# A change to a kernel

A Trainium2 kernel in raw Bass. Each change is traced through the code before it is run; then its result is given, and at the end why.

## The inputs

From the reference program:

~~~python
kernel_name = 'mk_gnn_preln_d2_gnn_r8_11ff59'
~~~

The reference program's inputs, by name, type and shape:

~~~text
x: float32 [12500, 128]
src: int32 [200000]
dst: int32 [200000]
L0_gnn_Wq: float32 [128, 128]
L0_gnn_bq: float32 [128]
L0_gnn_Wk: float32 [128, 128]
L0_gnn_bk: float32 [128]
L0_gnn_Wv: float32 [128, 128]
L0_gnn_bv: float32 [128]
L0_gnn_Wo: float32 [128, 128]
L0_gnn_bo: float32 [128]
L0_gnn_g1: float32 [128]
L0_gnn_b1: float32 [128]
L0_gnn_g2: float32 [128]
L0_gnn_b2: float32 [128]
L0_gnn_W1: float32 [128, 512]
L0_gnn_bf1: float32 [512]
L0_gnn_W2: float32 [512, 128]
L0_gnn_bf2: float32 [128]
L1_gnn_eps: float32 [1]
L1_gnn_W1: float32 [128, 128]
L1_gnn_b1: float32 [128]
L1_gnn_W2: float32 [128, 128]
L1_gnn_b2: float32 [128]
~~~

## The kernel

This version passes the check below. Parts that the changes do not touch are left out, as marked.

~~~python
import concourse.bass as bass
from concourse import mybir
from contextlib import ExitStack
F32 = mybir.dt.float32
I32 = mybir.dt.int32
ALU = mybir.AluOpType
ACT = mybir.ActivationFunctionType
AX = mybir.AxisListType
P = 128
N = 12500
E = 200000
HID = 128
NH = 8
HD = HID // NH
# ... lines 15 to 17 left out
NODE_COLS = -(-N // P)
# ... lines 19 to 21 left out
GN = P * G
LASTG = NODE_COLS // G - 1
# ... lines 24 to 33 left out
B = 16
BATCHES = -(-E // (P * B))
STEPS = B * BATCHES
# ... lines 37 to 39 left out
BPAIRS = BATCHES // 2
# ... lines 41 to 46 left out
RW = SW + NH
# ... lines 48 to 50 left out
SCALE = 1.0 / HD ** 0.5
# ... lines 52 to 63 left out
assert NODE_COLS % (2 * G) == 0 and 0 < LAST_EVEN < LAST_P < P and LAST_J and BATCHES % 2 == 0 and STEPS % SAMPLE == 0
class Carve:
# ... lines 66 to 78 left out
    def two(self, *shape):
        return [self.take(*shape) for _ in range(2)]
def spread(ap, n):
    return ap.unsqueeze(2).to_broadcast([ap.shape[0], ap.shape[1], n])
# ... lines 83 to 89 left out
def build(nc, a, out):
    ctx = ExitStack()
    with ctx:
        def sb(name, shape, dt=F32):
            return ctx.enter_context(nc.sbuf_tensor(name, shape, dt))
        def sem(name):
            return ctx.enter_context(nc.semaphore(name))
# ... lines 97 to 110 left out
        def by_group(tab, g):
            return tab[bass.ds(g * GN, GN), :].rearrange("(p j) f -> p j f", j=G)
        def last_parts(tab):
            rows = tab[LASTG * GN:N, :]
            whole = rows[0:LAST_P * G, :].rearrange("(p j) f -> p j f", j=G)
            return (((0, LAST_EVEN), G, whole[0:LAST_EVEN]), ((LAST_EVEN, LAST_P), G, whole[LAST_EVEN:LAST_P]),
                    ((LAST_P, LAST_P + 1), LAST_J, rows[LAST_P * G:LAST_N, :].rearrange("(p j) f -> p j f", p=1)))
# ... lines 118 to 121 left out
        keep = sb("keep", [P, STEPS + B])
# ... lines 123 to 125 left out
        earlier = sb("earlier", [P, P])
# ... lines 127 to 156 left out
        ps = ctx.enter_context(nc.psum_tensor("ps", [P, 8, 512], F32))
        def two_banks(b):
            flat = ps[:, b:b + 2, :].rearrange("p a b -> p (a b)")
            return flat[:, 0:GW], [flat[:, j * HID:(j + 1) * HID] for j in range(G)]
# ... lines 161 to 165 left out
        def column(ap, m):
            return ap[:, bass.ds(m, 1), :].rearrange("p a f -> p (a f)")
# ... lines 168 to 184 left out
        def norm_scale(dve, ln, n, rstd, nmr):
# ... lines 186 to 189 left out
            nc.vector.scalar_tensor_tensor(nmr, ln.mean_var[:, :, 0], -1.0, rstd, ALU.mult, ALU.mult)\
# ... lines 191 to 209 left out
        h0_b = cA.two(G, HID)
# ... lines 211 to 213 left out
        qkv_b = cA.two(G, 3 * HID)
# ... lines 215 to 232 left out
        starts_ge = cA.two(G, P)
# ... lines 234 to 236 left out
        look = cA.two(G, SAMPLE)
# ... lines 238 to 256 left out
        sums = cS.two(NODE_COLS)
# ... lines 258 to 281 left out
        shift_ps, starts_s = sem("shift_ps"), sem("starts_s")
        turns = sem("turns")
        h0_set, hn_set = sem("h0_set"), sem("hn_set")
        hn_T = sem("hn_T")
        hnT_set = sem("hnT_set")
        qkv_ps = sem("qkv_ps")
        kv_set = sem("kv_set")
        qk_s, scores_s = sem("qk_s"), sem("scores_s")
        q_set = sem("q_set")
        kv_stored = sem2("kv_stored")
        last_set = sem("last_set")
        last_io = sem("last_io")
        place = sem("place")
        patch_in = sem("patch_in")
# ... lines 296 to 301 stand in the diff
        masked = cB.take(NH, P)
        weight = cB.take(NH, P)
        weightT = cB.take(NH, P)
        stb = cB.two(B, RW)
        assert cB.at == KV_AT
        kvb = cB.two(B, 2 * HID)
        zrun = cB.two(NH * CW)
        keepz = cB.two(NH * CW)
# ... lines 310 to 316 stand in the diff
        patch_top = cB.take(NH)
        patch_low = cB.take(2, NH)
        patch_w = cB.take(2, NH)
        patch_add = cB.take(SW)
        q_now = ps[:, 0:4, :].rearrange("p a (b f) -> p (a b) f", f=HID)
        weighed = ps[:, 4:8, :].rearrange("p a (b f) -> p (a b) f", f=HID)
        probs = ps[:, 3, 2 * HID:2 * HID + NH * CW]
        score = ps[:, 4, 0:NH * CW].rearrange("p (h t) -> p h t", h=NH)
        run_max = ps[:, 4, 2 * HID:2 * HID + NH * CW]
        probs_h = probs.rearrange("p (h t) -> p h t", h=NH)
        edge_ready = sem("edge_ready")
        idx_set = sem("idx_set")
        gates_set = sem("gates_set")
# ... lines 330 to 335 stand in the diff
        state_s = sem("state_s")
        chunk_s = sem("chunk_s")
        chunk_ps, chunk_act = sem("chunk_ps"), sem("chunk_act")
        patch_io, patch_done = sem("patch_io"), sem("patch_done")
        cC = Carve(arena)
        sg = cC.two(G, RW)
        beside = Carve(arena)
        beside.at = cB.at
        xg = beside.two(G, HID)
        vg = beside.two(G, HID)
        qg = cC.two(G, HID)
        top_c = cC.two(G, NH)
        low_c = cC.two(2, G * NH)
        w_c = cC.two(2, G * NH)
        rden = cC.two(G, NH)
        xT = cC.two(GW)
        gT = cC.two(FC, GW)
        xb = cC.two(G, HID)
        hn2 = cC.take(G, HID)
        gelu_load = cC.take(1)
        h2b = cC.two(G, HID)
        lnC = [Norm(f"lnC{t}", cC) for t in range(2)]
        rstd2, nmr2 = cC.two(G), cC.two(G)
        rstd3, nmr3 = cC.two(G), cC.two(G)
        assert cC.at <= cB.at
        sum_idx = sem("sum_idx")
        sg_in, ng_in = sem2("sg_in"), sem2("ng_in")
        attend_s = sem("attend_s")
        low1_s, w_cs, num_s, agg_s = (sem(n) for n in ("low1_s", "w_cs", "num_s", "agg_s"))
        (aggT_ps, aggT_s, att_ps, x1_s, hn2_s, hnT2_ps, hnT2_s, ff1_ps, gelu_s, ff2_ps, xsum_s, xb_s, x2_s,
         h2_s) = (sem(n) for n in ("aggT_ps", "aggT_s", "att_ps", "x1_s", "hn2_s", "hnT2_ps", "hnT2_s",
                                   "ff1_ps", "gelu_s", "ff2_ps", "xsum_s", "xb_s", "x2_s", "h2_s"))
        h0_s = sem("h0_s")
# ... lines 369 to 378 stand in the diff
        cE = Carve(arena)
        cE.at = cD.at
        ng = cE.two(G, HID)
        hg = cE.two(G, HID)
        hT = cE.two(GW)
        rT = cE.two(GW)
        end_idx, eps_set = sem("end_idx"), sem("eps_set")
        nsum_in, h2_in = sem2("nsum_in"), sem2("h2_in")
        masked_s, h_s, hT_ps, hT_s, mlp1_ps, relu_s, mlp2_ps, xb2_s, out_s = (sem(n) for n in (
            "masked_s", "h_s", "hT_ps", "hT_s", "mlp1_ps", "relu_s", "mlp2_ps", "xb2_s", "out_s"))
        out_stored = sem("out_stored")
        LAST_DMAS = 3
        NG_DMAS = 2
        LAST = (BATCHES - 1) % 2
        BW = 16 * B
        GWAIT = 16 * G
        def settle(eng):
            eng.sem_inc(turns, 1)
        def last_batch(n):
            return isinstance(n, int) and n == BATCHES - 1
# ... lines 399 to 402 left out
        def _(sp):
# ... lines 404 to 420 left out
            def zero_fill(i, first):
                for k in range(2):
# ... lines 423 to 425 left out
                    sp.dma_start(q_edges[bass.ds((i * 2 + k) * P * B, P * B), :].rearrange("(p b) f -> p b f", b=B), zeros)\
                        .then_inc(q_zeroed[k], 16)
            repeat(sp, BPAIRS, zero_fill)
            for k in range(2):
                sp.wait_ge(q_zeroed[k], 16 * BPAIRS)
# ... lines 431 to 441 left out
            sp.dma_start(qb[0], q_rows[:, 0:B, :]).then_inc(q_in[0], 16)
            def store_b(n, k):
                sp.wait_ge(state_s, n + 1)
                settle(sp)
                sp.wait_ge(top_out, n + 1)
                settle(sp)
                sp.wait_ge(z_out, n + 1)
                settle(sp)
                sp.dma_start(by_step(states0)[:, bass.ds(n * B, B), :], stb[k]).then_inc(states_out[k], 16)
            def batch_b(i, first):
                for k in range(2):
                    n = i * 2 + k
                    if not last_batch(n):
                        if not (first and k == 0):
                            sp.wait_ge(q_filled, n)
                            settle(sp)
                        sp.dma_start(qb[1 - k], q_rows[:, bass.ds(n * B + B, B), :]).then_inc(q_in[1 - k], 16)
                    if not (first and k == 0):
                        store_b(n - 1, 1 - k)
            repeat(sp, BPAIRS, batch_b, tail=1)
# ... lines 462 to 476 left out
            store_b(BATCHES - 1, LAST)
# ... lines 478 to 483 left out
            def batch_d(i, first):
                for k in range(2):
# ... lines 486 to 488 left out
                    sp.dma_start(by_step(states1)[:, bass.ds(n * B, B), :], rows[k]).then_inc(sums_out[k], 16)
            repeat(sp, BPAIRS, batch_d)
            def store_out(i):
                sp.wait_ge(out_s, i * 2 + 2)
                settle(sp)
                sp.dma_start(out[bass.ds(i * 2 * GN, 2 * GN), :].rearrange("(g p j) f -> p g (j f)", p=P, j=G),
                             nodes[:, bass.ds(i * 2 * G, 2 * G), :].rearrange("p (g j) f -> p g (j f)", j=G))\
# ... lines 496 to 513 left out
        def _(pool):
# ... lines 515 to 534 left out
            nc.gpsimd.affine_select(out=ident[:], in_=ident[:], compare_op=ALU.not_equal, fill=1.0, base=0,
                                    pattern=[[-1, P]], channel_multiplier=1).then_inc(masks, 1)
            nc.gpsimd.affine_select(out=back_one, in_=back_one, compare_op=ALU.not_equal, fill=1.0, base=1,
                                    pattern=[[-1, P]], channel_multiplier=1).then_inc(masks, 1)
            nc.gpsimd.affine_select(out=wrap, in_=wrap, compare_op=ALU.not_equal, fill=1.0, base=1 - P,
                                    pattern=[[-1, P]], channel_multiplier=1).then_inc(masks, 1)
            nc.gpsimd.affine_select(out=earlier[:], in_=earlier[:], compare_op=ALU.is_gt, fill=0.0, base=0,
                                    pattern=[[-1, P]], channel_multiplier=1).then_inc(masks, 1)
            def sort_edges():
# ... lines 544 to 564 left out
                with pool.Fori(0, E // T) as i:
                    here = bass.ds(i * T, T)
# ... lines 567 to 572 left out
                    nc.gpsimd.tensor_copy(dst_cols[0:T, bass.ds(i, 1)], tile_dst[0:T, :]).then_inc(sort_s, 1)
# ... lines 574 to 580 left out
                    nc.gpsimd.tensor_tensor(same[0:T, 1, 0:T], same[0:T, 0, 0:T], earlier[0:T, 0:T], ALU.mult)\
# ... lines 582 to 590 left out
                    nc.gpsimd.tensor_tensor(rank_cols[0:T, bass.ds(i, 1)], tile_count[0:T, :], same[0:T, 1, 0:1], ALU.add)\
# ... lines 592 to 601 left out
                scan_step(nc.gpsimd.tensor_copy(sums[0], counts))
                now, shift = 0, 1
                while shift < NODE_COLS:
                    scan_step(nc.gpsimd.tensor_copy(sums[1 - now][:, 0:shift], sums[now][:, 0:shift]))
                    scan_step(nc.gpsimd.tensor_tensor(sums[1 - now][:, shift:NODE_COLS], sums[now][:, shift:NODE_COLS],
                                                      sums[now][:, 0:NODE_COLS - shift], ALU.add))
                    now, shift = 1 - now, shift * 2
                move(total_tab, sums[now][:, NODE_COLS - 1:NODE_COLS])
                move(totals, total_tab.rearrange("p o -> (p o)").partition_broadcast(P))
                scan_step(nc.gpsimd.tensor_tensor(totals, totals, earlier[:], ALU.mult))
                for half in HALVES:
                    scan_step(nc.gpsimd.tensor_tensor(totals[:, 0:half], totals[:, 0:half], totals[:, half:2 * half], ALU.add))
                scan_step(nc.gpsimd.tensor_tensor(counts, sums[now], counts, ALU.subtract))
                scan_step(nc.gpsimd.tensor_tensor(counts, counts, totals[:, 0:1].to_broadcast([P, NODE_COLS]), ALU.add))
                move(by_p, counts)
                with pool.Fori(0, E // T) as i:
                    pool.dma_start(tile_src[0:T, :], a["src"][bass.ds(i * T, T)].rearrange("(p o) -> p o", o=1))\
                        .then_inc(src_in, 16)
                    nc.gpsimd.tensor_copy(tile_dst[0:T, :], dst_cols[0:T, bass.ds(i, 1)]).then_inc(pos_s, 1)
# ... lines 621 to 626 left out
                    nc.gpsimd.tensor_tensor(tile_sum[0:T, :], tile_count[0:T, :], rank_cols[0:T, bass.ds(i, 1)], ALU.add)\
# ... lines 628 to 672 left out
            def scatter_q(g):
                pool.wait_ge(starts_s, g // 2 + 1)
                pool.wait_ge(q_set, g + 1)
                rows_zeroed = pool.value_load(need_i[P - 1:P, g:g + 1], min_val=1, max_val=BATCHES)
# ... lines 677 to 697 left out
            for b in range(B):
                gather(kvb[0][:, b, :], kv_tab, idx[0][:, b:b + 1], kv_in[0])
# ... lines 700 to 710 left out
            def batch_b(i, first):
                for k in range(2):
                    n = i * 2 + k
                    if first and k == 0:
                        continue
                    pool.wait_ge(idx_set, n + 1)
                    if not first:
                        pool.wait_ge(weighed_s, n - 1)
                    settle(pool)
                    for b in range(B):
                        gather(kvb[k][:, b, :], kv_tab, idx[k][:, b:b + 1], kv_in[k])
            repeat(pool, BPAIRS, batch_b)
            for k in range(2):
                pool.wait_ge(states_out[k], 16 * BPAIRS)
# ... lines 725 to 728 left out
            def add_x(g, k):
                pool.wait_ge(x1_s, g + 1)
                nc.gpsimd.tensor_tensor(xb[k], nodes[:, bass.ds(g * G, G), :], bf2[:].unsqueeze(1).to_broadcast([P, G, HID]), ALU.add)\
# ... lines 732 to 750 left out
            def batch_d(i, first):
                for k in range(2):
                    n = i * 2 + k
                    pool.wait_ge(idx1_set, n + 1)
# ... lines 755 to 757 left out
                    for b in range(B):
# ... lines 759 to 761 left out
                        gather(rows[k][:, b, :], h2_tab, idx[k][:, b:b + 1], rows_in[k])
            repeat(pool, BPAIRS, batch_d)
            for k in range(2):
                pool.wait_ge(sums_out[k], 16 * BPAIRS)
# ... lines 766 to 780 left out
        def _(act):
# ... lines 782 to 787 left out
            def relu0(g, k, added):
# ... lines 789 to 792 left out
                norm_act(h0_b[k], [column(nodes, g * G + j) for j in range(G)], ACT.Relu,
                         lambda j: rstd0[:, bass.ds(g * G + j, 1)], lambda j: nmr0[:, bass.ds(g * G + j, 1)])\
                    .then_inc(h0_set, 1)
            def keep_q(g, k):
# ... lines 797 to 800 left out
                nc.scalar.copy(q_ring[:, g % Q_RING, :, :], qkv_b[k][:, :, 0:HID]).then_inc(q_set, 1)
# ... lines 802 to 818 left out
                        keep_q(g - 1, 1 - k)
                        store_kv(g - 1, 1 - k)
            norm_root(act, lnA[0], 1)
            norm_root(act, lnA[0], 2)
            relu0(0, 0, None)
            for i in range(PAIRS):
                group_a(i, i == 0)
            keep_q(2 * PAIRS - 1, 1)
            store_kv(2 * PAIRS - 1, 1)
            act.wait_ge(last_set, 1)
            act.dma_start(last_tab[0:1, :], zeros[0:1, 0, 0:1].bitcast(I32)).then_inc(last_io, 16)
            act.dma_start(last_tab[1:NP + 1, :].rearrange("(g p j) o -> p g (j o)", p=P, j=G),
                          upto_i.rearrange("p (g j) -> p g j", j=G)).then_inc(last_io, 16)
            for k in range(2):
# ... lines 833 to 839 stand in the diff
                               pen[:, bass.ds(n * B, B)].unsqueeze(1).to_broadcast([P, NH, B])).then_inc(gates_set, 1)
            gates(0, 0)
# ... lines 842 to 850 stand in the diff
                    nc.scalar.copy(idx[k][:], src_all[:, bass.ds((n + 2) * B, B)]).then_inc(idx_set, 1)
                    act.wait_ge(dif_s, n + 1)
                    nc.scalar.activation(probs, dif.rearrange("p h t -> p (h t)"), ACT.Exp, scale=SCALE)\
                        .then_inc(probs_s, 1)
                    if not first:
                        act.wait_ge(states_out[k], i * 16)
                    nc.scalar.copy(stb[k][:, :, SW:RW].rearrange("p b h -> p h b"), top[:, :, 1:CW])\
                        .then_inc(top_out, 1)
# ... lines 859 to 864 stand in the diff
            act.wait_ge(chunk_ps, 2)
            nc.scalar.copy(weightT.rearrange("p h c -> p (h c)"), ps[:, 2:4, :].rearrange("p a b -> p (a b)"))\
                .then_inc(chunk_act, 1)
            act.wait_ge(chunk_s, 9)
            nc.scalar.activation(patch_w, patch_low, ACT.Exp, scale=SCALE).then_inc(chunk_act, 1)
            act.wait_ge(patch_io, 32)
            for k in range(2):
                nc.scalar.copy(idx[k][:], src_all[:, k * B:(k + 1) * B]).then_inc(idx1_set, 1)
            def norm2_T(g, k):
                act.wait_ge(hnT2_ps, g + 1)
                nc.scalar.activation(xT[k], two_banks(4 * k)[0], ACT.Identity, bias=cols[:, 3:4], scale=cols[:, 2:3])\
                    .then_inc(hnT2_s, 1)
            def norm3(g, k, start, stop, stored=None):
                if stored is not None:
# ... lines 879 to 899 left out
            def group_c(i, first):
                for k in range(2):
# ... lines 902 to 906 left out
                    nc.scalar.copy(xT[k], two_banks(4 * k)[0]).then_inc(aggT_s, 1)
# ... lines 908 to 914 left out
                    nc.scalar.activation(gelu_load, eps_t[:], ACT.Gelu)
                    if not first:
                        norm3(g - 2, k, 0, FIRST_COLUMNS, None if isinstance(i, int) and i == 1 else i * 16 - 16)
            loop_exp(0, 0)
            repeat(act, PAIRS, group_c, peel=2, tail=1)
            norm2_T(2 * PAIRS - 1, 1)
            gelus(2 * PAIRS - 1, 1, True)
            for k in range(2):
                norm_root(act, lnC[1], 2 * PAIRS - 1 + k)
                norm3(2 * PAIRS - 2 + k, k, 0, G, PAIRS * 16 - 16)
            act.wait_ge(sum_s, 1)
            def batch_d(i, first):
                for k in range(2):
                    n = i * 2 + k
# ... lines 929 to 936 stand in the diff
            nc.scalar.copy(sameT, ps[:, 0, 0:P]).then_inc(sameT_s, 1)
            def group_e(i, first):
                for k in range(2):
                    g = i * 2 + k
                    act.wait_ge(hT_ps, g + 1)
                    nc.scalar.copy(hT[k], two_banks(4 * k)[0]).then_inc(hT_s, 1)
                    act.wait_ge(mlp1_ps, g + 1)
                    nc.scalar.activation(rT[k].rearrange("p (h f) -> p h f", h=2), halves(4 * k + 2), ACT.Relu,
                                         bias=gb1[:]).then_inc(relu_s, 1)
            repeat(act, PAIRS, group_e)
        @block.tensor
        def _(pe):
            pe.wait_ge(order_s, ORDER_STEPS)
            nc.tensor.matmul(ps[:, 6, 0:1], ones[:], disorder_f, start=True, stop=True).then_inc(disorder_ps, 1)
# ... lines 951 to 960 left out
            def group_a(i, first):
                for k in range(2):
# ... lines 963 to 977 left out
                    for j in range(G):
# ... lines 979 to 982 left out
                        elif not (first and k == 0):
# ... lines 984 to 1004 left out
            pe.wait_ge(state_s, BATCHES)
            pe.wait_ge(z_out, BATCHES)
            for h in range(NH):
                nc.tensor.matmul(ps[:, 4, h * HD:(h + 1) * HD], weightT[:, h, :],
                                 stb[LAST][:, B - 1, h * HD:(h + 1) * HD], start=True, stop=True)
                done = nc.tensor.matmul(ps[:, 4, HID + h:HID + h + 1], weightT[:, h, :],
                                        stb[LAST][:, B - 1, HID + h:HID + h + 1], start=True, stop=True)
# ... lines 1012 to 1063 left out
            pe.wait_ge(sum_s, BATCHES + 1)
            nc.tensor.matmul(ps[:, 1, 0:HID], sameT, rows[LAST][:, B - 1, :], start=True, stop=True)\
                .then_inc(carry1_ps, 1)
            pe.wait_ge(row1_s, 1)
            def group_e(i, first):
                for k in range(2):
                    g = i * 2 + k
                    flat, tiles = two_banks(4 * k)
# ... lines 1072 to 1088 left out
        def _(dve):
# ... lines 1090 to 1104 left out
            step(nc.vector.tensor_tensor(step_back, ident[:], back_one, ALU.subtract))
# ... lines 1106 to 1113 left out
            look_step(nc.vector.tensor_tensor(keep[:, 1:STEPS], dst_f[:, 0:STEPS - 1], dst_f[:, 1:STEPS], ALU.is_gt))
            look_step(nc.vector.tensor_reduce(disorder_f, keep[:, 1:STEPS], AX.X, ALU.add))
# ... lines 1116 to 1124 left out
            step(nc.vector.tensor_scalar(first_less_j, first_less_j, -1.0, dst_f[:, 0:1], ALU.mult, ALU.add))
# ... lines 1126 to 1130 left out
            def last_edges(g, k, i):
                cols_g = bass.ds(g * G, G)
                dve.wait_ge(look_in[k], i * GWAIT + GWAIT)
                nc.vector.tensor_tensor(cmp3, look[k].bitcast(I32), spread(node_f[:, cols_g], SAMPLE), ALU.is_le)\
                    .then_inc(count_s, 1)
                dve.wait_ge(count_s, g * 2 + 1)
                nc.vector.tensor_reduce(cnt3, cmp3, AX.X, ALU.add).then_inc(count_s, 1)
                dve.wait_ge(count_s, g * 2 + 2)
                nc.vector.scalar_tensor_tensor(upto_f[:, cols_g], block_f[:, cols_g], float(SAMPLE), cnt3,
                                               ALU.mult, ALU.add).then_inc(last_s, 1)
            def place_starts(pair):
# ... lines 1142 to 1156 left out
                nc.vector.tensor_scalar(start_f[:, here], has_edges[:, here], -NOWHERE, NOWHERE, ALU.mult, ALU.add)\
# ... lines 1158 to 1174 left out
            def products(g, k):
                dve.wait_ge(kv_set, g * G + G)
                if g:
                    dve.wait_ge(scores_s, g)
                nc.vector.tensor_tensor(qk, qkv_b[k][:, :, 0:HID], qkv_b[k][:, :, HID:2 * HID], ALU.mult).then_inc(qk_s, 1)
            def loop_scores(g):
                dve.wait_ge(qk_s, g + 1)
                nc.vector.tensor_reduce(self_e[:, bass.ds(g * G, G), :], qk.rearrange("p j (h d) -> p j h d", d=HD), AX.X,
# ... lines 1183 to 1185 left out
            def scale0(g):
                cols_g = bass.ds(g * G, G)
                norm_scale(dve, lnA[0], g + 1, rstd0[:, cols_g], nmr0[:, cols_g])
            def group_a(i, first):
                for k in range(2):
                    g = i * 2 + k
                    cols_g = bass.ds(g * G, G)
                    nc.vector.tensor_tensor(starts_ge[k], row_node.unsqueeze(1).to_broadcast([P, G, P]),
                                            spread(first_less_j[:, cols_g], P), ALU.is_ge).then_inc(starts, 1)
# ... lines 1195 to 1206 left out
                    nc.vector.tensor_tensor(nodes[:, g * G:g * G + G, :], h0_b[k], bo[:].unsqueeze(1).to_broadcast([P, G, HID]),
# ... lines 1208 to 1210 left out
                    elif not first:
# ... lines 1212 to 1214 left out
                    if g:
                        products(g - 1, 1 - k)
# ... lines 1217 to 1220 left out
                    nc.vector.tensor_tensor(cmp2, got[:, :, 0:SAMPLES], spread(node_f[:, cols_g], SAMPLES), ALU.is_le)\
                        .then_inc(search_s, 1)
                    dve.wait_ge(search_s, g * 4 + 1)
                    nc.vector.tensor_reduce(cnt2, cmp2, AX.X, ALU.add).then_inc(search_s, 1)
# ... lines 1225 to 1227 left out
                    nc.vector.scalar_tensor_tensor(block_f[:, cols_g], got[:, :, SAMPLES], float(SAMPLES), blk2,
                                                   ALU.mult, ALU.add).then_inc(search_s, 1)
# ... lines 1230 to 1240 left out
            products(2 * PAIRS - 1, 1)
# ... lines 1242 to 1245 left out
            step(nc.vector.tensor_scalar(diag, ident[:], dst_f[:, STEPS - 1:STEPS], None, ALU.mult))
            assert steps[0] == PREP_DIAG
            step(nc.vector.memset(keep[:], 0.0))
            step(nc.vector.tensor_tensor(keep[:, 1:STEPS], dst_f[:, 1:STEPS], dst_f[:, 0:STEPS - 1], ALU.is_equal))
            step(nc.vector.tensor_scalar(pen[:], keep[:], -1.0, BIG, ALU.add, ALU.mult))
            dve.wait_ge(last_rows, 1)
            step(nc.vector.tensor_scalar(last_row, ps[:, 6, 0:P], dst_f[:, 0:1], None, ALU.is_equal))
            step(nc.vector.tensor_tensor(same_dst[:], last_row, earlier[:], ALU.mult))
            step(nc.vector.tensor_scalar(same_pen[:], same_dst[:], -1.0, BIG, ALU.add, ALU.mult))
# ... lines 1255 to 1269 left out
            stage(nc.vector.tensor_tensor(patch_f[:, 2:3], patch_f[:, 0:1], patch_f[:, 1:2], ALU.is_ge))
            stage(nc.vector.tensor_copy(patch_i[:, 0:1], patch_f[:, 0:1]))
            stage(nc.vector.scalar_tensor_tensor(patch_i[:, 1:2], patch_f[:, 2:3], NOWHERE, patch_f[:, 0:1],
                                                 ALU.mult, ALU.add))
            assert placed[0] == PLACED
            for k in range(2):
                dve.wait_ge(kv_stored[k], 16 * PAIRS)
            dve.wait_ge(q_set, 2 * PAIRS)
            nc.vector.memset(stb[1][:, B - 1, :], 0.0)
            nc.vector.memset(top, -BIG)
            for k in range(2):
                nc.vector.memset(zrun[k], 0.0)
                nc.vector.memset(keepz[k], 0.0)
            for k in range(2):
# ... lines 1284 to 1295 stand in the diff
            for b in range(1, B):
                dve.drain()
                fill(0, 0, b)
            dve.drain()
            chunked = [0]
            def link(ins):
                chunked[0] += 1
                ins.then_inc(chunk_s, 1)
                dve.wait_ge(chunk_s, chunked[0])
            def chunk_tops():
                link(nc.vector.tensor_tensor(diag8, ident[:].unsqueeze(1).to_broadcast([P, NH, P]),
                                             spread(top[:, :, B], P), ALU.mult))
            def chunk_weights():
                dve.wait_ge(chunk_ps, 1)
                link(nc.vector.tensor_tensor(masked, ps[:, 0:2, :].rearrange("p a (h c) -> p (a h) c", c=P),
                                             same_pen[:].unsqueeze(1).to_broadcast([P, NH, P]), ALU.add))
                link(nc.vector.tensor_reduce(carry_max, masked, AX.X, ALU.max))
                link(nc.vector.tensor_tensor(masked, masked, spread(carry_max, P), ALU.subtract))
            def masked_weights():
                dve.wait_ge(chunk_act, 1)
                link(nc.vector.tensor_tensor(weight, weight, same_dst[:].unsqueeze(1).to_broadcast([P, NH, P]), ALU.mult))
            PIECES = 4
            def products(n, k, arrived, piece):
                b0, b1 = piece * B // PIECES, (piece + 1) * B // PIECES
                dve.wait_ge(kv_in[k], arrived)
                keys = kvb[k][:, b0:b1, 0:HID]
                done = nc.vector.tensor_tensor(keys, keys, q_now[:, b0:b1, :], ALU.mult)
                if piece == PIECES - 1:
# ... lines 1324 to 1406 stand in the diff
            link(nc.vector.tensor_tensor(patch_low[:, 1, :], carry_max, patch_top, ALU.subtract))
            link(nc.vector.tensor_copy(patch_row[:, SW:RW], patch_top))
            dve.wait_ge(chunk_act, 3)
            by_head = patch_row[:, 0:HID].rearrange("p (h d) -> p h d", d=HD)
            link(nc.vector.tensor_tensor(by_head, by_head, spread(patch_w[:, 0, :], HD), ALU.mult))
            link(nc.vector.tensor_tensor(patch_row[:, HID:SW], patch_row[:, HID:SW], patch_w[:, 0, :], ALU.mult))
            dve.wait_ge(chunk_ps, 3)
            link(nc.vector.tensor_tensor(patch_add[:, 0:HID].rearrange("p (h d) -> p h d", d=HD),
                                         ps[:, 4, 0:HID].rearrange("p (h d) -> p h d", d=HD),
                                         spread(patch_w[:, 1, :], HD), ALU.mult))
            link(nc.vector.tensor_tensor(patch_add[:, HID:SW], ps[:, 4, HID:SW], patch_w[:, 1, :], ALU.mult))
            nc.vector.tensor_tensor(patch_row[:, 0:SW], patch_row[:, 0:SW], patch_add, ALU.add).then_inc(patch_done, 1)
            dve.wait_ge(patch_io, 32)
            for k in range(2):
                nc.vector.tensor_copy(node_idx[k][:], sum_i[:, k * G:(k + 1) * G]).then_inc(sum_idx, 1)
            def loop_maxima(g, k, i):
                loop = self_e[:, bass.ds(g * G, G), :]
# ... lines 1424 to 1428 left out
                nc.vector.tensor_tensor(low[0], tops, top_c[k], ALU.subtract).then_inc(attend_s, 1)
                nc.vector.tensor_tensor(low[1], loop, top_c[k], ALU.subtract).then_inc(low1_s, 1)
            def norm2(g, k, used):
# ... lines 1432 to 1436 left out
                for j in range(G):
                    done = nc.vector.tensor_scalar(hn2[:, j, :], column(nodes, g * G + j), rstd2[k][:, j:j + 1], nmr2[k][:, j:j + 1],
                                                   ALU.mult, ALU.add)
                done.then_inc(hn2_s, 1)
            def attend(g, k, i, between):
                n = g + 1
                vals_h = vg[k].rearrange("p j (h d) -> p j h d", d=HD)
# ... lines 1444 to 1450 left out
                states = sg[k][:, :, 0:HID].rearrange("p j (h d) -> p j h d", d=HD)
                nc.vector.tensor_tensor(states, states, w[0].unsqueeze(3).to_broadcast([P, G, NH, HD]), ALU.mult)\
                    .then_inc(attend_s, 1)
                nc.vector.tensor_tensor(vals_h, vals_h, w[1].unsqueeze(3).to_broadcast([P, G, NH, HD]), ALU.mult)\
                    .then_inc(attend_s, 1)
                nc.vector.tensor_tensor(rden[k], sg[k][:, :, HID:SW], w[0], ALU.mult).then_inc(attend_s, 1)
# ... lines 1457 to 1463 left out
                nc.vector.tensor_tensor(rden[k], rden[k], spread(has_edges[:, bass.ds(g * G, G)], NH), ALU.mult)\
# ... lines 1465 to 1467 left out
                nc.vector.tensor_tensor(qg[k].rearrange("p j (h d) -> p j h d", d=HD), vals_h,
                                        rden[k].unsqueeze(3).to_broadcast([P, G, NH, HD]), ALU.mult).then_inc(agg_s, 1)
                nc.vector.tensor_copy(node_idx[k][:], sum_i[:, bass.ds((g + 2) * G, G)]).then_inc(sum_idx, 1)
            def add_attention(g, k):
                dve.wait_ge(att_ps, g + 1)
                tiles = two_banks(4 * k + 2)[0].rearrange("p (j f) -> p j f", j=G)
                here = nodes[:, bass.ds(g * G, G), :]
# ... lines 1475 to 1478 left out
            def add_ffn(g, k):
# ... lines 1480 to 1482 left out
                nc.vector.tensor_tensor(nodes[:, bass.ds(g * G, G), :], tiles, xb[k], ALU.add).then_inc(x2_s, 1)
# ... lines 1484 to 1496 left out
            loop_maxima(0, 0, 0)
            repeat(dve, PAIRS, group_c, peel=2, tail=1)
            add_attention(2 * PAIRS - 1, 1)
            norm2(2 * PAIRS - 1, 1, 2 * PAIRS - 1)
            norm_scale(dve, lnC[1], 2 * PAIRS - 2, rstd3[1], nmr3[1])
            for k in range(2):
                add_ffn(2 * PAIRS - 2 + k, k)
                norm_scale(dve, lnC[1], 2 * PAIRS - 1 + k, rstd3[k], nmr3[k])
            for k in range(2):
                dve.wait_ge(h2_stored[k], 16 * PAIRS)
            for k in range(2):
                nc.vector.tensor_copy(node_idx[k][:], sum_i[:, k * G:(k + 1) * G]).then_inc(end_idx, 1)
            nc.vector.memset(rows[1][:, B - 1, :], 0.0).then_inc(sum_s, 1)
# ... lines 1510 to 1521 stand in the diff
                        if b == B - 1:
                            done.then_inc(sum_s, 1)
            for i in range(BPAIRS):
                batch_d(i, i == 0)
            dve.wait_ge(row1_io, 16)
            dve.wait_ge(carry1_ps, 2)
            nc.vector.tensor_tensor(patch_row1, patch_row1, ps[:, 1, 0:HID], ALU.add).then_inc(row1_s, 1)
            dve.wait_ge(row1_io, 32)
            nc.vector.tensor_scalar_add(eps1[:], eps1[:], 1.0).then_inc(eps_set, 1)
            dve.wait_ge(eps_set, 1)
            def output(g, k):
                here = nodes[:, bass.ds(g * G, G), :]
                nc.vector.tensor_tensor(here, here, gb2[:].unsqueeze(1).to_broadcast([P, G, HID]), ALU.add)\
# ... lines 1535 to 1539 left out
            def group_e(i, first):
                for k in range(2):
                    g = i * 2 + k
                    dve.wait_ge(nsum_in[k], i * GWAIT + GWAIT)
                    nc.vector.tensor_tensor(ng[k], ng[k], spread(has_edges[:, bass.ds(g * G, G)], HID), ALU.mult)\
                        .then_inc(masked_s, 1)
                    nc.vector.tensor_copy(node_idx[k][:], sum_i[:, bass.ds((g + 2) * G, G)]).then_inc(end_idx, 1)
                    dve.wait_ge(h2_in[k], i * 16 + 16)
                    dve.wait_ge(masked_s, g + 1)
                    nc.vector.scalar_tensor_tensor(hg[k], hg[k], eps1[:], ng[k], ALU.mult, ALU.add).then_inc(h_s, 1)
# ... lines 1550 to 1571 left out
~~~

## The check

Each version is built for the chip and then run in the instruction-level simulator with its race detector on. The run must end, and the outputs must be finite and agree with the reference within bounds. A version can fail by a data race, a semaphore race, a deadlock, NaN or inf, wrong values, a read of memory that it has not written, or a refusal by the build. The simulator fills memory that was never written with NaN and refuses most reads of bytes that still belong to an earlier tile.

## Change 1, to the kernel above

~~~diff
--- before.py
+++ after.py
@@ -296,6 +296,8 @@
         qs_out = [sem(f"qs_out{t}") for t in range(Q_RING)]
         q_first_in = sem("q_first_in")
         CW = B + 1
+        LATE = B - 3
+        BANK_STEPS = 4
         cB = Carve(arena)
         qb = cB.two(B, HID)
         diag8 = cB.take(NH, P)
@@ -310,7 +312,6 @@
         top = cB.take(NH, CW)
         dif = cB.take(NH, CW)
         penb = cB.two(NH * CW + 1)
-        keepb = cB.two(B)
         carried = cB.take(HID)
         carry_max = cB.take(NH)
         patch_row = cB.take(RW)
@@ -330,6 +331,7 @@
         q_in, kv_in, states_out = sem2("q_in"), sem2("kv_in"), sem2("states_out")
         q_filled = sem("q_filled")
         prod_s, dif_s = sem("prod_s"), sem("dif_s")
+        scores_free, top_carried = sem("scores_free"), sem("top_carried")
         probs_s, top_out = sem("probs_s"), sem("top_out")
         zrun_s, z_out = sem("zrun_s"), sem("z_out")
         weighed_s = sem("weighed_s")
@@ -369,10 +371,9 @@
         h2_stored = sem2("h2_stored")
         cD = Carve(arena)
         rows = cD.two(B, HID)
-        keepd = cD.two(B)
         sameT = cD.take(P)
         patch_row1 = cD.take(HID)
-        idx1_set, keep1_set = sem("idx1_set"), sem("keep1_set")
+        idx1_set = sem("idx1_set")
         rows_in, sums_out = sem2("rows_in"), sem2("sums_out")
         sum_s, carry_read = sem("sum_s"), sem("carry_read")
         carry1_ps, sameT_s, row1_io, row1_s = (sem(n) for n in ("carry1_ps", "sameT_s", "row1_io", "row1_s"))
@@ -833,7 +834,6 @@
                 nc.scalar.copy(idx[k][:], src_all[:, k * B:(k + 1) * B]).then_inc(idx_set, 1)
             act.wait_ge(edge_ready, 1)
             def gates(n, k):
-                nc.scalar.copy(keepb[k], keep[:, bass.ds(n * B, B)]).then_inc(gates_set, 1)
                 nc.scalar.copy(keepz[k].rearrange("p (h t) -> p h t", h=NH)[:, :, 1:CW],
                                keep[:, bass.ds(n * B, B)].unsqueeze(1).to_broadcast([P, NH, B])).then_inc(gates_set, 1)
                 nc.scalar.copy(penb[k][:, 0:NH * CW].rearrange("p (h t) -> p h t", h=NH)[:, :, 1:CW],
@@ -842,9 +842,6 @@
             def batch_b(i, first):
                 for k in range(2):
                     n = i * 2 + k
-                    if not (first and k == 0):
-                        act.wait_ge(state_s, n)
-                        settle(act)
                     gates(n + 1, 1 - k)
                     act.wait_ge(prod_s, n + 1)
                     settle(act)
@@ -859,6 +856,8 @@
                     act.wait_ge(zrun_s, n + 1)
                     nc.scalar.copy(stb[k][:, :, HID:SW].rearrange("p b h -> p h b"),
                                    zrun[k].rearrange("p (h t) -> p h t", h=NH)[:, :, 1:CW]).then_inc(z_out, 1)
+                    act.wait_ge(scores_free, n + 1)
+                    nc.scalar.copy(score[:, :, 0], top[:, :, B]).then_inc(top_carried, 1)
             repeat(act, BPAIRS, batch_b)
             act.wait_ge(chunk_s, 4)
             nc.scalar.activation(weight, masked, ACT.Exp, scale=SCALE).then_inc(chunk_act, 1)
@@ -929,8 +928,6 @@
                     if not first:
                         act.wait_ge(sum_s, n)
                         settle(act)
-                    nc.scalar.copy(keepd[k], keep[:, bass.ds(n * B, B)]).then_inc(keep1_set, 1)
-                    if not first:
                         nc.scalar.copy(idx[k][:], src_all[:, bass.ds(n * B, B)]).then_inc(idx1_set, 1)
             repeat(act, BPAIRS, batch_d)
             act.wait_ge(carry1_ps, 1)
@@ -1284,12 +1281,11 @@
                 done = nc.vector.memset(penb[k], -BIG)
             done.then_inc(edge_ready, 1)
             def fill(n, k, b):
-                done = nc.vector.scalar_tensor_tensor(q_now[:, b, :], q_now[:, (b - 1) % B, :], keepb[k][:, b:b + 1],
+                done = nc.vector.scalar_tensor_tensor(q_now[:, b, :], q_now[:, (b - 1) % B, :], keep[:, n * B + b:n * B + b + 1],
                                                       qb[k][:, b, :], ALU.mult, ALU.add)
                 if b == B - 1:
                     done.then_inc(q_filled, 1)
             dve.wait_ge(edge_ready, 1)
-            dve.wait_ge(gates_set, 3)
             dve.wait_ge(q_in[0], 16)
             dve.wait_ge(q_first_in, 16)
             nc.vector.tensor_copy(q_now[:, 0, :], q_first[:])
@@ -1324,83 +1320,99 @@
                     done.then_inc(prod_s, 1)
             for piece in range(PIECES):
                 products(0, 0, BW, piece)
-            AHEAD = 5
             nc.vector.tensor_copy(score[:, :, 0], top[:, :, B])
-            def batch_b(i, first):
-                for k in range(2):
-                    n = i * 2 + k
-                    other = 1 - k
-                    st = stb[k][:, :, 0:HID]
+            def state(n, b):
+                rows_n = stb[n % 2][:, :, 0:HID]
+                done = nc.vector.scalar_tensor_tensor(rows_n[:, b, :], rows_n[:, b - 1, :] if b else carried,
+                                                      keep[:, n * B + b:n * B + b + 1], weighed[:, b, :],
+                                                      ALU.mult, ALU.add)
+                if b == BANK_STEPS - 1:
+                    done.then_inc(scores_free, 1)
+                if b == B - 1:
+                    done.then_inc(state_s, 1)
+            def fill_next(n, b):
+                if not last_batch(n):
+                    fill(n + 1, (n + 1) % 2, b)
+            def products_next(n, *pieces):
+                if not last_batch(n):
+                    for piece in pieces:
+                        products(n + 1, (n + 1) % 2, (n + 1) // 2 * BW + BW, piece)
+            def scores_and_probabilities(n):
+                k = n % 2
+                flat = score.rearrange("p h t -> p (h t)")
+                if n:
+                    dve.wait_ge(top_carried, n)
+                dve.drain()
+                nc.vector.tensor_reduce(score[:, :, 1:CW].rearrange("p h t -> p t h"),
+                                        kvb[k][:, :, 0:HID].rearrange("p b (h d) -> p b h d", d=HD), AX.X, ALU.add)
+                if not last_batch(n):
+                    dve.wait_ge(q_in[1 - k], (n + 1) // 2 * 16 + 16)
+                dve.wait_ge(gates_set, n * 2 + 2)
+                dve.drain()
+                nc.vector.tensor_tensor_scan(run_max, penb[k][:, 0:NH * CW], flat, 0.0, ALU.add, ALU.max)
+                fill_next(n, 0)
+                if n:
+                    state(n - 1, LATE)
+                    dve.wait_ge(top_out, n)
+                dve.drain()
+                nc.vector.tensor_tensor_scan(top.rearrange("p h t -> p (h t)")[:, ::-1],
+                                             penb[k][:, 1:NH * CW + 1][:, ::-1], run_max[:, ::-1], 0.0,
+                                             ALU.add, ALU.max)
+                fill_next(n, 1)
+                if n:
+                    state(n - 1, LATE + 1)
+                dve.drain()
+                nc.vector.tensor_tensor(dif, score, top, ALU.subtract).then_inc(dif_s, 1)
+                fill_next(n, 2)
+                if n:
+                    state(n - 1, LATE + 2)
+                dve.drain()
+                fill_next(n, 3)
+                dve.drain()
+                fill_next(n, 4)
+                if last_batch(n):
+                    chunk_tops()
+            def sums(n):
+                k = n % 2
+                dve.wait_ge(probs_s, n + 1)
+                nc.vector.tensor_tensor(carried.rearrange("p (h d) -> p h d", d=HD),
+                                        stb[1 - k][:, B - 1, 0:HID].rearrange("p (h d) -> p h d", d=HD),
+                                        spread(probs_h[:, :, 0], HD), ALU.mult)
+                nc.vector.tensor_tensor(weighed.rearrange("p b (h d) -> p b h d", d=HD),
+                                        kvb[k][:, :, HID:2 * HID].rearrange("p b (h d) -> p b h d", d=HD),
+                                        probs_h[:, :, 1:CW].rearrange("p h t -> p t h").unsqueeze(3)
+                                        .to_broadcast([P, B, NH, HD]), ALU.mult).then_inc(weighed_s, 1)
+                if n > 1:
+                    dve.wait_ge(states_out[k], n // 2 * 16)
+                dve.drain()
+                nc.vector.tensor_tensor(probs_h[:, :, 0], probs_h[:, :, 0],
+                                        zrun[1 - k].rearrange("p (h t) -> p h t", h=NH)[:, :, B], ALU.mult)
+                state(n, 0)
+                fill_next(n, 5)
+                if n > 1:
+                    dve.wait_ge(z_out, n - 1)
+                dve.drain()
+                nc.vector.tensor_tensor_scan(zrun[k], keepz[k], probs, 0.0, ALU.mult, ALU.add).then_inc(zrun_s, 1)
+                state(n, 1)
+                fill_next(n, 6)
+                for b in range(2, LATE):
                     dve.drain()
-                    nc.vector.tensor_reduce(score[:, :, 1:CW].rearrange("p h t -> p t h"),
-                                            kvb[k][:, :, 0:HID].rearrange("p b (h d) -> p b h d", d=HD), AX.X, ALU.add)
-                    last = last_batch(n)
-                    if not last:
-                        dve.wait_ge(gates_set, n * 3 + 6)
-                        if k == 0:
-                            dve.wait_ge(q_in[1], i * 16 + 16)
-                        else:
-                            dve.wait_ge(q_in[0], i * 16 + 32)
-                    dve.drain()
-                    if not last:
-                        fill(n + 1, other, 0)
-                    flat = score.rearrange("p h t -> p (h t)")
-                    nc.vector.tensor_tensor_scan(run_max, penb[k][:, 0:NH * CW], flat, 0.0, ALU.add, ALU.max)
-                    dve.drain()
-                    if not last:
-                        fill(n + 1, other, 1)
-                    if not (first and k == 0):
-                        dve.wait_ge(top_out, n)
-                    nc.vector.tensor_tensor_scan(top.rearrange("p h t -> p (h t)")[:, ::-1],
-                                                 penb[k][:, 1:NH * CW + 1][:, ::-1], run_max[:, ::-1], 0.0,
-                                                 ALU.add, ALU.max)
-                    dve.drain()
-                    if not last:
-                        fill(n + 1, other, 2)
-                    nc.vector.tensor_tensor(dif, score, top, ALU.subtract).then_inc(dif_s, 1)
-                    for b in range(3, AHEAD):
-                        if not last:
-                            dve.drain()
-                            fill(n + 1, other, b)
-                    if last:
-                        chunk_tops()
-                    dve.wait_ge(probs_s, n + 1)
-                    nc.vector.tensor_tensor(carried.rearrange("p (h d) -> p h d", d=HD),
-                                            stb[other][:, B - 1, 0:HID].rearrange("p (h d) -> p h d", d=HD),
-                                            spread(probs_h[:, :, 0], HD), ALU.mult)
-                    nc.vector.tensor_tensor(weighed.rearrange("p b (h d) -> p b h d", d=HD),
-                                            kvb[k][:, :, HID:2 * HID].rearrange("p b (h d) -> p b h d", d=HD),
-                                            probs_h[:, :, 1:CW].rearrange("p h t -> p t h").unsqueeze(3)
-                                            .to_broadcast([P, B, NH, HD]), ALU.mult).then_inc(weighed_s, 1)
-                    dve.drain()
-                    nc.vector.tensor_tensor(probs_h[:, :, 0], probs_h[:, :, 0],
-                                            zrun[other].rearrange("p (h t) -> p h t", h=NH)[:, :, B], ALU.mult)
-                    if not first:
-                        dve.wait_ge(states_out[k], i * 16)
-                    for b in range(B):
-                        if b:
-                            dve.drain()
-                        done = nc.vector.scalar_tensor_tensor(st[:, b, :], st[:, b - 1, :] if b else carried,
-                                                              keepb[k][:, b:b + 1], weighed[:, b, :], ALU.mult, ALU.add)
-                        if b == B - 1:
-                            done.then_inc(state_s, 1)
-                        if b == 1:
-                            if not first:
-                                dve.wait_ge(z_out, n - 1)
-                            nc.vector.tensor_tensor_scan(zrun[k], keepz[k], probs, 0.0, ALU.mult, ALU.add)\
-                                .then_inc(zrun_s, 1)
-                        if b + AHEAD < B and not last:
-                            fill(n + 1, other, b + AHEAD)
-                        elif b == B // 2 and last:
-                            chunk_weights()
-                        elif b == B - 2 and last:
-                            masked_weights()
-                        elif b < B - 1 and not last:
-                            products(n + 1, other, i * BW + (k + 1) * BW, b + AHEAD - B)
-                        if b == B - 1 and not last:
-                            nc.vector.tensor_copy(score[:, :, 0], top[:, :, B])
-            for i in range(BPAIRS):
-                batch_b(i, i == 0)
+                    state(n, b)
+                    if b + 5 < B:
+                        fill_next(n, b + 5)
+                    elif b == B - 5:
+                        products_next(n, 0, 1)
+                    else:
+                        products_next(n, 2, 3)
+                    if last_batch(n) and b == B // 2:
+                        chunk_weights()
+            for n in range(BATCHES):
+                scores_and_probabilities(n)
+                sums(n)
+            for b in range(LATE, B):
+                dve.drain()
+                state(BATCHES - 1, b)
+            masked_weights()
             dve.wait_ge(patch_io, 16)
             link(nc.vector.tensor_tensor(patch_top, patch_row[:, SW:RW], carry_max, ALU.max))
             link(nc.vector.tensor_tensor(patch_low[:, 0, :], patch_row[:, SW:RW], patch_top, ALU.subtract))
@@ -1510,12 +1522,11 @@
             def batch_d(i, first):
                 for k in range(2):
                     n = i * 2 + k
-                    dve.wait_ge(keep1_set, n + 1)
                     dve.wait_ge(rows_in[k], i * BW + BW)
                     for b in range(B):
                         dve.drain()
                         behind = rows[k][:, b - 1, :] if b else rows[1 - k][:, B - 1, :]
-                        done = nc.vector.scalar_tensor_tensor(rows[k][:, b, :], behind, keepd[k][:, b:b + 1],
+                        done = nc.vector.scalar_tensor_tensor(rows[k][:, b, :], behind, keep[:, n * B + b:n * B + b + 1],
                                                               rows[k][:, b, :], ALU.mult, ALU.add)
                         if b == 0:
                             done.then_inc(carry_read, 1)
~~~

### Trace

1. The diff in order.
 - Constants `LATE = 13` and `BANK_STEPS = 4` are added.
 - - `keepb` leaves carve cB, `keepd` leaves cD, and the semaphore `keep1_set` goes.
 - `scores_free` and `top_carried` are new semaphores.
 - ACT `gates` loses one copy (three increments become two). ACT `batch_b` loses its `state_s` wait and gains a tail copy into `score[:, :, 0]`. ACT `batch_d` loses the keep copy.
 - DVE `fill` reads `keep` directly, and the wait `gates_set, 3` goes.
 - DVE `batch_b` becomes `scores_and_probabilities(n)` and `sums(n)`, with states 13 to 15 of a batch deferred into the next one.
 - `masked_weights` moves after the last states.
 - DVE `batch_d` reads `keep`.

2. Carve sizes. cB in floats: qb 4096, diag8 1024, three [8,128] tiles 3072, stb 2·16·144 = 4608, kvb 8192, zrun and keepz 544, top and dif 272, penb 274. This reaches 22082, where `keepb` stood, so only `carried` and the patch tiles move, down 32. The new end is 22538. Does `assert cC.at <= cB.at` still hold? G is 7, taken from 98 columns and the two-bank width. sg 2016, qg 1792, the small tiles to 4480, xT to 6272, gT with FC 4 to 13440, xb, hn2 and h2b to about 17921, then Norm tiles of a few hundred. FC and Norm are left out, but thousands of floats remain, so the assert holds. `xg` starts at the new cB end, with nothing of cB under it. In cD, `rows` stays put; `sameT` and `patch_row1` move by 32 and are written late.

3. `keep` as a scalar operand. `step(nc.vector.memset(keep[:], 0.0))` and the `is_equal` write come from DVE before the memsets that raise `edge_ready`, which DVE awaits. The old ACT copies read the same bytes in both phases, so the contents survive to phase D. The batch loops are Python `range`, so `n * B + b` is an integer below STEPS. The operand is a [P,1] fp32 SBUF operand, legal for VectorE. Closed.

4. `gates_set`. `gates(0,0)` gives 2, and ACT iteration n gives 2 more for n+1. DVE waits `n * 2 + 2`: 2 for n=0, 4 for n=1. Correct. Can `gates(n+1)` overwrite `penb[1-k]` or `keepz[1-k]` while batch n-1 reads them, now that `state_s` is not awaited? In iteration n-1 ACT waited `dif_s, n`, which follows both penb scans with drains, and `zrun_s, n`, which is the keepz scan itself. Closed. The idx copy still has `prod_s, n + 1`, which implies that the gather of batch n arrived. The stb copies still have `states_out[k]`.

5. PSUM bank 4. `score` takes columns 0–135 and `run_max` 256–391; these are weighed steps 0, 1 and 2, 3. State steps 0–3 read bank 4, steps 4–7 bank 5, and 13–15 bank 7. State 3 raises `scores_free`, after drains behind states 0–2. ACT waits for n+1 and then writes `score[:, :, 0]`. Can DVE touch bank 4 meanwhile? Its next accesses are states 4–12 (banks 5–7), fills 9–15 and products (banks 0–3). The next bank-4 access is the reduce of batch n+1, behind `dve.wait_ge(top_carried, n)`. That value is exactly one increment per finished batch. The Trainium skill says that ACT and DVE in one bank and quadrant collide; the wait separates them here. The same wait covers the ACT read of `top` before the next `top` scan, and `top_out, n` covers the other copy.

6. The last ACT copy, after `scores_free` reaches BATCHES, writes bank 4, and PE later writes `ps[:, 4, ...]`. PE uses `weightT`, written by a later ACT instruction raising `chunk_act`. ScalarE is strict FIFO by the Trainium skill. PE's own wait on it is left out, but it reads what that copy writes, as before.

7. Bank 3. `probs` at columns 256–391 overlays q steps 14 and part of 15. ACT writes it after `dif_s`. `fill_next(n, 0)` reads old step 15, but is issued before the `dif` instruction with two drains between. Products of batch n finished earlier. During the ACT write DVE runs fill 2–4 (banks 0, 1) and state 15 (bank 7). Fill 14 comes at b=9 in `sums`, after `zrun` has read probs. Closed.

8. Fills. 0–4 in scores, 5 and 6 in `sums`, and b=2..10 give 7..15. Each adjacent pair has a drain between. At b=11 products 0, 1 read q steps 0–7; at b=12 products 2, 3 read 8–15 after the drain behind fill 15. The arrival count `(n+1)//2 * BW + BW` gives 256 for batch 1 and 512 for batch 2, as the old formula did. The q_in count gives 16 for batch 1 and 32 for batch 2. The next reduce is behind a drain.

9. States. State 12 is the last in `sums`; 13, 14 and 15 follow in the next scores, each after a drain. `carried` reads `stb[1 - k][:, B - 1]` after state 15, with two drains between. For n=0 that row is the memset zero. The next batch's multiply overwrites the weighed tile only after state 15, with two drains between. `states_out[k], n // 2 * 16` comes before state 0: n=2 needs 16, the store of batch 0. `z_out, n - 1` guards zrun reuse. `probs_h[:, :, 0]` is updated before the scan with a drain between.

10. Is there a cycle? Scores(n) needs q load n+1; SP issues it on `q_filled, n`, met in `sums(n-2)`, before its `store_b(n-1)` wait on `state_s, n`. State 15 of n-1 needs only `top_out, n`, from ACT iteration n-1. ACT iteration n-1 needs the store of n-3, whose state finished in scores(n-2). Pool's gather n+1 needs `weighed_s, n`. No cycle.

11. The tail. `chunk_tops` is link 1, `chunk_weights` at b=8 links 2–4, and `masked_weights` link 5 after state 15. ACT waits 4, and the later 9 lands on the `patch_row` copy, as links 6–9. PE's banks 0–1 are free of fills in the last batch. ACT reaches its exp after `scores_free`, raised at state 3, so `chunk_act` arrives.

12. Phase D. Removing `keep1_set` leaves `rows_in` as the guard of the rows. The idx copy stays under `if not first` with `sum_s`. The local name `sums` shadows the buffer only inside the DVE block; no printed DVE line uses the buffer.

13. Each instruction has at most one PSUM tensor input. The riskiest new access is the ACT write of `score[:, :, 0]` in bank 4, closed by `act.wait_ge(scores_free, n + 1)` and `dve.wait_ge(top_carried, n)`. No fault was found in the printed lines; the forecast is a pass.

Verdict before the run: it passes the check (chance of passing: 85 in 100).

### Result

The version passed the check.

## Why change 1 passed

A near version failed with a data race:

~~~text
PsumBankConflict: PSUM bank conflict (core 0): DVE WRITE(ps) and the earlier Activation WRITE(ps) both use PSUM bank 4, partitions 0-31, and nothing orders them: the earlier instruction is Activation instruction #280 and engine DVE is only synchronized with Activation instructions through #277.
Prior Instruction I-2679 : ACT TensorCopy wait:S[scores_free]>=1 out=[dt.float32@ps_set+2048:[[4096, 128], [17, 8]]] in=[dt.float32@arena_set+21552:[[28600, 128], [17, 8]]]  update:S[top_carried]++1
[cut]
~~~

From that version to this one:

~~~diff
--- before.py
+++ after.py
@@ -1341,4 +1341,6 @@
                 k = n % 2
                 flat = score.rearrange("p h t -> p (h t)")
+                if n:
+                    dve.wait_ge(top_carried, n)
                 dve.drain()
                 nc.vector.tensor_reduce(score[:, :, 1:CW].rearrange("p h t -> p t h"),
@@ -1347,6 +1349,4 @@
                     dve.wait_ge(q_in[1 - k], (n + 1) // 2 * 16 + 16)
                 dve.wait_ge(gates_set, n * 2 + 2)
-                if n:
-                    dve.wait_ge(top_carried, n)
                 dve.drain()
                 nc.vector.tensor_tensor_scan(run_max, penb[k][:, 0:NH * CW], flat, 0.0, ALU.add, ALU.max)
~~~

The riskiest place is `score[:, :, 0]`. The carry from `top` used to be a DVE copy in DVE's own order. It is now an ACT write into PSUM bank 4 while DVE runs on.

Two waits hold it. ACT waits `scores_free, n + 1`, raised by state step 3, the last step of `weighed` in bank 4. DVE waits `top_carried, n` before the `tensor_reduce` that next writes `score`. Between them DVE touches only banks 0–3 and 5–7.

The near version had the same `top_carried` wait, but after the reduce and before the `run_max` scan. That protects the bytes: the reduce writes columns `1:CW`, ACT writes column 0. It does not protect the bank. The message names a DVE write and the ACT copy I-2679, waiting `S[scores_free]>=1` and raising `top_carried`, both in bank 4. The value 1 belongs to batch 0, and the only DVE write that the wait moved across is the reduce, so the DVE write is the reduce of n = 1.

The rule, from the message and the Trainium skill's PSUM page, is that two engines may not be in one bank and quadrant unordered, disjoint columns included. By that page the near version could raise a collision on a chip, where the two accesses overlap in time; not run.

The trace in hindsight. The forecast was right. Step 5 decided it: it took the bank as the unit and closed both directions with `scores_free` and the `top_carried` wait ahead of the reduce.

Step 5 is false in "fills 9–15". At b = 3 `state(n, b)` raises `scores_free` and `fill_next(n, b + 5)` follows, so the fills are 8–15. Fill 8 writes bank 2 and reads bank 1, so the finding stands.

Step 2 is false in "only `carried` and the patch tiles move": `carry_max`, taken between them, moves down 32 too. The sizes and the finding stand.

Step 10 is false in "needs only `top_out, n`". State 13, and so state 15, also stands behind `top_carried, n`, `gates_set` and `q_in`. The first two come from ACT iteration n-1 or earlier, so no cycle follows.

G and FC in step 2, PE's waits in step 6 and its banks in step 11 rest on left-out lines; the pass settles them for the checker.

To carry over. When a small copy into PSUM moves to another engine, order the whole bank: put the wait before the other engine's first access to that bank, even where the columns are disjoint, and not merely before the first read of the copied bytes.
